# Batched transformer block: modulated symmetric-score attention followed by a feed-forward layer

A Trainium2 kernel in raw Bass, and a series of changes to it. Each change is traced through the code, then its result is given.

The kernel advances one batch per call of `part`: `over_batches` issues `part` for "before", "first", "second", a `Fori` of middle batches, "last" and "after". In each phase every engine works through its own ordered list of steps such as `SC.0` or `MF.1`, and steps marked `+` or `-` belong to the next or the previous batch. SP loads inputs and stores results by DMA, PE forms modulation vectors, scores and products in the PSUM tensors `score`, `col` and `acc`, and DVE and ACT evacuate them and, with Pool, normalise, exponentiate and split values into high and low parts. Semaphores with running counts, such as `scores_read`, `max_done` and `modT_mm`, order the lists against each other. `keep_busy` issues identity matmuls into `score[0][:, 0:P]` whose values are not used.

## The inputs

The reference program's inputs, by name, type and shape:

~~~text
L0_attn_x: float32 [8, 1024, 256]
L0_attn_w_lhs: float32 [1, 1, 256]
L0_attn_w_rhs: float32 [1, 1, 256]
L0_ffn_W1: float32 [256, 1024]
L0_ffn_b1: float32 [1024]
L0_ffn_W2: float32 [1024, 256]
L0_ffn_b2: float32 [256]
L0_c: float32 [8, 256]
L0_wmod: float32 [256, 1536]
~~~

## The kernel

This version passes the check below. Parts that the changes do not touch are left out, as marked.

~~~python
from contextlib import ExitStack
import concourse.bass as bass
from concourse import mybir
F32 = mybir.dt.float32
F32R = mybir.dt.float32r
ALU = mybir.AluOpType
ACT = mybir.ActivationFunctionType
AX = mybir.AxisListType
P = 128
EPS = 1e-5
BEFORE_STEPS = {
    "pe": """
        MA.0+ T0.0+ MF.1+ MF.0+ SA.0+ T0.1+
    """,
    "act": """
        MA.0+ T0.0+ T0.1+
    """,
    "dve": """
        L1.0+ SI.0+ N0.0+ L1.1+ T0.0+ N0.1+ T0.1+
    """,
    "pool": """
        L1.0+ N0.0+ L1.1+ N0.1+
    """,
    "sp": """
    """,
}
FIRST_STEPS = {
    "pe": """
        MF.2 MF.3 SC.0 SC.1 MD.0 SC.2 SC.3 SC.4 SC.5 MB.0 SC.6 SC.7 AU.0 AU.1 AV.0 WR.0 AV.1 MB.1 AV.2 AV.3 AV.4
        AV.5 AV.6 AV.7 TP.0
    """,
    "act": """
        WS.0 N1.0+ EU.0 EU.1 EU.2 EX.0 MC.0 EU.3 L1.0+ EX.1 EX.2 TH.0+ EX.3 N1.1+ EX.4 EX.5 RL.0+ EX.6 N2.0
        EX.7 TH.1+ RL.1+ T2.0
    """,
    "dve": """
        MF.0 WQ.0 SC.0 SC.1 L1.0+ SC.2 GA.0 SC.3 BH.0+ SC.4 SC.5 SU.0 SU.1 SC.6 SC.7 SU.2 SB.0 SB.1 SU.3 SB.2
        L1.1+ AV.0 SB.3 SB.4 AV.1 AV.2 BH.1+ SB.5 AV.3 TH.0+ SB.6 AV.4 SB.7 XG.0 AV.5 AV.6 TH.1+ AV.7 XG.1
        T2.0 VO.0
    """,
    "pool": """
        L1.0+ WS.0 XC.0 WQ.0 L1.1+ XC.1 XC.2 XC.3 L2.0 L2.1
    """,
    "sp": """
        GB.0 SH.0+ AM.0 XT.1+ RH.0+ SH.1+ RH.1+ X0.0+
    """,
}
SECOND_STEPS = {
    "pe": """
        SC.0 SC.1 F.0- SC.2 F.1- SC.3 F.2- SC.4 SC.5 G.0- F.3- F.4- SC.6 F.5- G.1- G.2- SC.7 F.6- G.3- F.7-
        G.4- G.5- G.6- G.7- F.8- F.9- F.10- G.8- F.11- AV.0 AV.1 F.12- F.13- G.9- AV.2 G.10- G.11- F.14- AV.3
        F.15- AV.4 AV.5 G.12- G.13- AV.6 AV.7 G.14- G.15-
    """,
    "act": """
        N2.1- VN.0 F.0- F.1- V.0 F.2- VN.1 F.3- T2.1- F.4- N1.0+ F.5- F.6- V.1 F.7- L1.0+ MP.0 F.8- F.9- EX.0
        SM.0 EX.1 SM.1 F.10- EX.2 F.11- N1.1+ EX.3 SM.2 TH.0+ F.12- MP.1 SM.3 F.13- EX.4 SM.4 EX.5 SM.5 TH.1+
        N2.0 EX.6 SM.6 EX.7 SM.7 F.14- F.15- MC.0 RL.0+ RL.1+ T2.0
# ... lines 58 to 73 left out
STEPS = {
# ... lines 75 to 99 left out
LAST_STEPS = {
# ... lines 101 to 124 left out
AFTER_STEPS = {
# ... lines 126 to 143 left out
    def __init__(self, orders, which, turn_base):
        suffixes = {"-": "prev", "+": "next"}
        self.steps = {}
        for engine, order in orders.items():
            self.steps[engine] = []
            for step in order.split():
                if suffixes.get(step[-1], "this") in which:
                    kind, number = step.rstrip("+-").split(".")
                    self.steps[engine].append((kind, int(number)))
        self.has = which
        self.turn_base = turn_base
        self.turns = [step for step in self.steps["dve"] if step[0] in ("TH", "T2")]
    def turn(self, b, kind, n):
        return self.turn_base(b) + self.turns.index((kind, n))
def phases(NB):
    made = {}
    def add(name, which, turn_base, steps):
        made[name] = Phase(steps, which, turn_base)
        return len(made[name].turns)
# ... lines 163 to 170 left out
def block_kernel(nc, x, w_lhs, w_rhs, W1, b1, W2, b2, cT, wmod, out):
    NB, ROWS, D = x.shape
    FF = W1.shape[1]
    T = ROWS // P
    DK = D // P
    FT = FF // P
    HR = ROWS // 2
    HT = T // 2
    QP = 32
    Q = P // QP
    RING = 3
    VW = D + 2
    VP = D + 4
    assert T == 8 and DK == 2 and FT == 8 and HR == 512 and NB >= 4
    NF = 2 * FT
    first_col = [P * j for j in range(T)]
    first_col[3], first_col[7] = 2 * P, 6 * P
    QCOLS = [(0, 1, 2), (1, 2, 3), (2, 3), (0, 3)]
    UPPER, TURNS = 26, 6
    PACKED = [0, 3, 6, 8]
    MAX_ORDER = [3, 0, 1, 2]
    PH = phases(NB)
    x_rows = x.rearrange("b (h t p) d -> b h p t d", p=P, h=2)
    out_rows = out.rearrange("b (h t p) d -> b h p t d", p=P, h=2)
    mod_rows = nc.dram_tensor("mod_rows", [NB, 4, D], F32, kind="Internal").ap()
    score_blocks = nc.dram_tensor("score_blocks", [2, P, Q * 2 * P], F32, kind="Internal").ap()
    quarter_blocks = nc.dram_tensor("quarter_blocks", [2, P, Q * TURNS * QP], F32, kind="Internal").ap()
    max_rows = nc.dram_tensor("max_rows", [2, P, HT], F32, kind="Internal").ap()
    block_rows = nc.dram_tensor("block_rows", [P, D * HT], F32, kind="Internal").ap()
    with ExitStack() as ctx:
        sb = lambda name, shape, dt=F32: ctx.enter_context(nc.sbuf_tensor(name, shape, dt))
        psum = lambda name, shape: ctx.enter_context(nc.psum_tensor(name, shape, F32))
        sem = lambda name: ctx.enter_context(nc.semaphore(name))
# ... lines 204 to 211 left out
        S = sb("S", [P, T, ROWS])
# ... lines 213 to 219 left out
        with nc.sbuf_tensor("W1_sb", [P, DK, FF], F32) as W1_sb, nc.sbuf_tensor("W2_sb", [P, FT, D], F32) as W2_sb:
            pass
        with nc.sbuf_tensor("stage", [P, 2, Q, HT, 2, QP], F32) as stage, \
                nc.sbuf_tensor("stage_lr", [P, T, P], F32) as stage_lr, nc.sbuf_tensor("soft", [P, RING, T, P], F32) as soft:
            stage_q = [q.rearrange("p a b -> p (a b)")[:, 0:Q * TURNS * QP] for q in (soft[:, RING - 1], stage_lr[:])]
        Phi, Plo = sb("Phi", [P, RING, T, P], F32R), sb("Plo", [P, RING, T, P], F32R)
        with nc.sbuf_tensor("L_first", [P, DK, ROWS], F32) as L_first, nc.sbuf_tensor("R_first", [P, DK, ROWS], F32) as R_first:
# ... lines 227 to 229 left out
        with nc.sbuf_tensor("V_unsplit", [P, T, 2 * VP], F32) as V_unsplit:
            V_first = V_unsplit[:, :, VP:VP + VW]
        V = sb("V", [P, T, 2 * VP], F32R)
# ... lines 233 to 266 left out
        acc = psum("acc", [P, 2, 2, D])
        mod_a_ps = score[1][:, 0:2 * DK * NB]
        mod_b_ps = acc[:, 0, 0, 0:4 * DK * NB]
        by_batch_ps = acc[0:NB * 4 * DK, 1, 0, 0:P]
        max_ps = score[1]
        max_in = [stage[:, 0].rearrange("p u v t r -> p (u v t r)")[:, 0:HR], s_flat[:, at:at + HR]]
        featT_ps = [[col[0][:], col[1][:]], [score[1][:, 0:HR], score[1][:, HR:ROWS]]]
        first_max = [col[0], col[1]]
        first_turn = [score[1][:, 0:HR], score[1][:, HR:ROWS]]
        last_acc = [score[t // 2][:, t % 2 * HR:t % 2 * HR + D] for t in range(HT)]
        av_ps = [score[0][:, 0:VW], score[0][:, HR:HR + VW]]
        c_in, scale_in, bias_in = sem("c_in"), sem("scale_in"), sem("bias_in")
        wmod_a_in, wmod_b_in, w_in = sem("wmod_a_in"), sem("wmod_b_in"), sem("w_in")
        mods_stored = sem("mods_stored")
        ln1_in = sem("ln1_in")
        x_in = [sem("x_in0"), sem("x_in1")]
        scale_mod_in, shift_mod_in, gb_b2_in, gb_in = sem("scale_mod_in"), sem("shift_mod_in"), sem("gb_b2_in"), sem("gb_in")
        stored = [sem("stored0"), sem("stored1")]
        passed = sem("passed")
        const_ready, pool_const = sem("const_ready"), sem("pool_const")
        silu_step, sig_step = sem("silu_step"), sem("sig_step")
        modT_mm, mod_mm, mod_step = sem("modT_mm"), sem("mod_mm"), sem("mod_step")
        row_cols_ready = sem("row_cols_ready")
        modT_ready, mods_ready = sem("modT_ready"), sem("mods_ready")
        w_hi_ready, w_ready = sem("w_hi_ready"), sem("w_ready")
# ... lines 292 to 317 left out
        def wait(eng, semaphore, value):
            if not (isinstance(value, int) and value <= 0):
                eng.wait_ge(semaphore, value)
        def wait_apart(eng, semaphore, value):
            eng.wait_ge(semaphore, value)
            eng.sem_inc(passed, 1)
        def over_batches(eng, part):
            part(-1, PH["before"])
            part(0, PH["first"])
            part(1, PH["second"])
            with eng.Fori(2, NB - 1) as b:
                part(b, PH["middle"])
            part(NB - 1, PH["last"])
            part(NB, PH["after"])
        block = ctx.enter_context(nc.Block())
        @block.sync
        def _(sp):
            sp.sem_inc(stored[1], 16)
            wmod_rows = wmod.rearrange("(k p) n -> p k n", p=P)
            sp.dma_start(x_cur[:, 0:HT, :], x_rows[0, 0]).then_inc(x_in[0], 16)
            sp.dma_start(cT_sb, cT.rearrange("(k p) b -> p k b", p=P)).then_inc(c_in, 16)
            sp.dma_start(wmod_a, wmod_rows[:, :, 0:2 * D]).then_inc(wmod_a_in, 16)
            sp.dma_start(wl[:], w_lhs).then_inc(scale_in, 16)
            sp.dma_start(wr[:], w_rhs).then_inc(scale_in, 16)
            sp.dma_start(x_cur[:, HT:T, :], x_rows[0, 1]).then_inc(x_in[1], 16)
            sp.dma_start(wmod_b, wmod_rows[:, :, 2 * D:6 * D]).then_inc(wmod_b_in, 16)
            sp.dma_start(b1T[:], b1).then_inc(bias_in, 16)
            sp.dma_start(b2T[:], b2).then_inc(bias_in, 16)
            sp.dma_start(W1_sb[:], W1.rearrange("(k p) n -> p k n", p=P)).then_inc(w_in, 16)
            sp.dma_start(W2_sb[:], W2.rearrange("(i p) d -> p i d", p=P)).then_inc(w_in, 16)
            sp.dma_start(ln_t[:], x_rows[1, 0]).then_inc(ln1_in, 16)
            sp.wait_ge(mods_ready, 1)
            sp.dma_start(mod_rows.rearrange("b a (k c) -> (b a k) c", c=P), by_batch).then_inc(mods_stored, 16)
            sp.wait_ge(mods_stored, 16)
            def store_blocks(turn):
                sp.wait_ge(blocks_done, turn + 1)
                sp.dma_start(block_rows, blocks[:]).then_inc(blocks_stored, 16)
            def load_turned(turn, without_dma):
                sp.wait_ge(blocks_stored, 16 * (turn - without_dma) + 16)
                for q in range(Q):
                    cols = slice(q * DK * P, (q + 1) * DK * P)
                    sp.dma_start(blocks[q * QP:(q + 1) * QP, :].rearrange("a (i f) -> a i f", i=Q),
                                 block_rows[:, cols].rearrange("(i a) f -> a i f", a=QP)).then_inc(turned, 16)
            def part(b, ph):
                f = b - 1
                for kind, n in ph.steps["sp"]:
# ... lines 364 to 404 left out
                    elif kind == "MW":
                        sp.wait_ge(max_ready, 2 * b + n - 1)
                        sp.dma_start(max_rows[n], row_max[:, n * HT:(n + 1) * HT]).then_inc(max_stored, 16)
                    elif kind == "MR":
                        sp.wait_ge(max_stored, 16 * (2 * b + n - 1))
                        sp.dma_start(max_in[n], max_rows[n].rearrange("p a -> (p a)").partition_broadcast(P)).then_inc(max_loaded, 16)
                    elif kind == "XT":
                        if n == 1 and ph is not PH["first"]:
                            sp.wait_ge(v_ln, HT * (2 * b + 1))
                        else:
                            sp.wait_ge(blocks_done, ph.turn(b, "TH", 0) + 1 if n == 1 else ph.turn(b, "T2", 1) + 1)
                        sp.dma_start(ln_t[:], x_rows[b + 1, n]).then_inc(ln1_in, 16)
                    elif kind == "X1":
                        sp.wait_ge(xg_done, T // 2 * b)
                        sp.dma_start(x_cur[:, HT:T, :], x_rows[b, 1]).then_inc(x_in[1], 16)
                    elif kind == "X0":
                        sp.wait_ge(xg_done, T // 2 * b + 2)
                        if ph is PH["first"]:
                            sp.wait_ge(ln2_done, 1)
                        sp.dma_start(x_cur[:, 0:HT, :], x_rows[b + 1, 0]).then_inc(x_in[0], 16)
                    elif kind == "O0":
                        sp.wait_ge(out_done, 4 * f + 2)
# ... lines 427 to 446 left out
        def _(pe):
            def wmod_part(kk, m, start, width):
                staged, at = (wmod_a, m * D) if m < 2 else (wmod_b, (m - 2) * D)
                return staged[:, kk, at + start:at + start + width]
            def keep_busy(count):
                for _ in range(count):
                    nc.tensor.matmul(score[0][:, 0:P], ident[:], ident[:], start=True, stop=True)
            def modulation_by_feature(part, modT):
                for k in range(DK):
                    for kk in range(DK):
                        last = nc.tensor.matmul(modT[:, k * NB:(k + 1) * NB], wmod_part(kk, part, k * P, P), siluT[:, kk, :],
                                                start=(kk == 0), stop=(kk == DK - 1))
                return last
            def part(b, ph):
# ... lines 461 to 484 left out
                for kind, n in ph.steps["pe"]:
                    if kind == "SC":
# ... lines 487 to 499 left out
                        else:
                            pe.wait_ge(scores_read, T * b + n - 1)
                        tile = slice(n * P, (n + 1) * P)
                        if ph is PH["first"]:
# ... lines 504 to 512 left out
                            for i in range(at // P):
                                if i == at // P - 1:
                                    pe.wait_ge(scores_read, T * b + i + 1)
                                last = nc.tensor.transpose(score[n % 2][:, i * P:(i + 1) * P], S[:, i, n * P:(n + 1) * P], ident[:])
                            last.then_inc(scores_done, 1)
# ... lines 518 to 561 left out
                                nc.tensor.matmul(o, hid_hi[:, slot, cols], W2lo[:, it, :], start=False, stop=False, skip_group_check=True)
                                if i == NF - 1 and t == 0:
                                    pe.wait_ge(last_lo_done, 1)
                                last = nc.tensor.matmul(o, hid_lo[:, slot, cols], W2hi[:, it, :], start=False, stop=(it == FT - 1), skip_group_check=True)
                            last.then_inc(tile_done, 1)
                    elif kind == "MA":
                        pe.wait_ge(pool_const, 2)
                        keep_busy(16)
                        pe.wait_ge(silu_step, 1)
                        pe.wait_ge(wmod_a_in, 16)
                        for at, m in enumerate((1, 0)):
                            last = modulation_by_feature(m, mod_a_ps[:, at * DK * NB:(at + 1) * DK * NB])
                            if at == 0:
                                keep_busy(1)
                        last.then_inc(modT_mm, 1)
                        keep_busy(1)
                    elif kind == "T0":
                        pe.wait_ge(v_first[n], HT)
                        if n == 1:
                            pe.wait_ge(modT_ready, 2)
                        for kk in range(DK):
                            for t in range(HT):
                                last = nc.tensor.transpose(featT_ps[n][kk][:, t * P:(t + 1) * P], V_first[:, n * HT + t, kk * P:(kk + 1) * P], ident[:])
                            last.then_inc(featT_done, 1)
                        if n == 0:
                            keep_busy(3)
                    elif kind == "SA":
                        pe.wait_ge(l_ready, DK)
                        pe.wait_ge(r_ready, DK)
                        for kk in range(DK):
                            nc.tensor.matmul(score[0][:, 0:HR], L_first[:, kk, 0:P], R_first[:, kk, 0:HR], start=(kk == 0), stop=(kk == DK - 1))
                    elif kind == "MF":
                        pe.wait_ge(wmod_b_in, 16)
                        last = modulation_by_feature((4, 3, 2, 5)[n], mod_b_ps[:, n * DK * NB:(n + 1) * DK * NB])
                        if ph is PH["before"]:
                            keep_busy(1)
                        if n == 3:
                            last.then_inc(modT_mm, 1)
                    elif kind == "MD":
                        pe.wait_ge(row_cols_ready, 1)
                        nc.tensor.transpose(by_batch_ps, row_cols, ident[:]).then_inc(mod_mm, 1)
                    elif kind == "WR":
                        pe.wait_ge(w_ready, 2)
                    elif kind == "MB":
                        pe.wait_ge(scores_read, T * b + HT * (n + 1))
                        for j in range(n * HT, (n + 1) * HT):
                            o = first_max[n][:, j % HT * P:(j % HT + 1) * P]
                            last = nc.tensor.transpose(o, row_max[:, j:j + 1].broadcast_to([P, P]), ident[:])
                        last.then_inc(max_done, 1)
                    elif kind == "TP":
                        pe.wait_ge(ln2_done, 1)
                        for kk in range(DK):
                            for t in range(HT):
                                last = nc.tensor.transpose(first_turn[kk][:, t * P:(t + 1) * P], ln_t[:, t, kk * P:(kk + 1) * P], ident[:])
                            last.then_inc(featT_done if kk == 0 else blocks_done, 1)
                    elif kind == "AU":
                        if n == 0:
                            pe.wait_ge(scores_read, T - 1)
                        pe.wait_ge(exp_upper, n + 1)
                        for t in range(HT):
# ... lines 622 to 648 left out
        def _(act):
# ... lines 650 to 652 left out
            def part(b, ph):
                f = b - 1
                for kind, n in ph.steps["act"]:
                    if kind == "F":
# ... lines 657 to 661 left out
                        if n >= RING:
                            act.wait_ge(acc_done, NF * f + n - RING + 1)
                        nc.scalar.activation(hid_hi[:, n % RING, :], hid[:, n % 2, :], ACT.Copy).then_inc(hid_hi_done, 1)
                    elif kind in ("TH", "T2"):
                        mod = mod_a if kind == "TH" else mod_b
# ... lines 667 to 672 left out
                        if not by_tensor:
                            act.wait_ge(turned, 16 * Q * (turn if ph is PH["first"] else turn - 1) + 16 * Q)
                        for kk in range(DK):
                            wait(act, feat_done, DK * turn + kk - 1)
# ... lines 677 to 680 left out
                            nc.scalar.activation(rows, feature, ACT.Identity, scale=mod[:, kk:kk + 1],
                                                 bias=mod[:, DK + kk:DK + kk + 1]).then_inc(feat_mod, 1)
                            act.wait_ge(feat_mod, DK * turn + kk + 1)
                            if kind == "TH":
                                if n == 0 and kk == 0:
                                    act.wait_ge(scores_done, T * b + T)
                                if ph is PH["first"] and n == 0 and kk == 0:
                                    act.wait_ge(roots_ready, 2)
                                nc.scalar.activation(Lhi[:, kk, cols], featT[:, kk, :], ACT.Copy, scale=root[:, kk:kk + 1])
                                nc.scalar.activation(Rhi[:, kk, cols], featT[:, kk, :], ACT.Copy, scale=root_r[:, kk:kk + 1]).then_inc(feat_hi, 1)
                            else:
                                nc.scalar.activation(h2hi[:, kk, cols], featT[:, kk, :], ACT.Copy).then_inc(feat_hi, 1)
                    elif kind == "MP":
                        act.wait_ge(scores_read, T * b + HT * (n + 1))
                        act.wait_ge(max_loaded, 16 * (2 * b + n - 1))
                        nc.scalar.activation(max_ps[:, n * HR:(n + 1) * HR].rearrange("p (a r) -> p a r", a=HT), max_in[n].rearrange("p (r a) -> p a r", a=HT), ACT.Copy).then_inc(max_done, 1)
                    elif kind == "RL":
                        cols = slice(n * HR, (n + 1) * HR)
                        for kk in range(DK):
                            act.wait_ge(feat_done, DK * ph.turn(b, "TH", n) + kk + 1)
                            nc.scalar.activation(Rlo[:, kk, cols], Llo[:, kk, cols].bitcast(F32), ACT.Copy, scale=sign_r[:, kk:kk + 1]).then_inc(right_lo, 1)
                    elif kind == "WS":
                        act.wait_ge(bias_in, 32)
                        act.wait_ge(w_in, 32)
                        nc.scalar.activation(W1hi[:], W1_sb[:], ACT.Copy).then_inc(w_hi_ready, 1)
                        nc.scalar.activation(W2hi[:], W2_sb[:], ACT.Copy).then_inc(w_hi_ready, 1)
                    elif kind == "L1" and n == 0:
                        nc.scalar.activation(mod_a[:], mod_cols[:, b + 1, 0:2 * DK], ACT.Copy).then_inc(mod_a_ready, 1)
                    elif kind == "MA":
                        act.wait_ge(modT_mm, 1)
                        modT = mod_a_ps.rearrange("p (n b) -> p b n", b=NB)
                        nc.scalar.activation(mod_cols[:, :, 0:DK], modT[:, :, 0:DK], ACT.Identity, bias=1.0).then_inc(modT_ready, 1)
                        nc.scalar.activation(mod_cols[:, :, DK:2 * DK], modT[:, :, DK:2 * DK], ACT.Copy).then_inc(modT_ready, 1)
                        act.wait_ge(modT_ready, 2)
                        act.wait_ge(scale_in, 32)
                        for kk in range(DK):
                            nc.scalar.activation(mod_l[:, kk::DK], mod_cols[:, 0, kk:2 * DK:DK], ACT.Copy, scale=wl[:, kk:kk + 1]).then_inc(mod_l_ready, 1)
                    elif kind == "T0":
                        cols = slice(n * HR, (n + 1) * HR)
# ... lines 720 to 727 left out
                    elif kind == "MC":
                        if ph is PH["first"]:
                            act.wait_ge(modT_ready, 4)
                        nc.scalar.activation(mod_b[:], mod_cols[:, b, 2 * DK:4 * DK], ACT.Copy).then_inc(mod_b_ready, 1)
                    elif kind == "VN":
                        act.wait_ge(x_in[n], 16 * (b + 1))
                        act.wait_ge(ln1_rstd, 2 * b + n + 1)
                        wait(act, v_done, 2 * b + n - 2)
                        for t in range(HT):
                            i = n * HT + t
                            nc.scalar.activation(ln_v[:, t, :], x_cur[:, i, :], ACT.Identity, scale=rs1[:, i:i + 1], bias=nb1[:, i:i + 1]).then_inc(v_mean, 1)
                    elif kind == "V":
                        act.wait_ge(v_ln, HT * (2 * b + n - 1))
                        act.wait_ge(av_done, T * b)
                        nc.scalar.activation(V[:, n * HT:(n + 1) * HT, VP:VP + D], ln_v[:], ACT.Copy).then_inc(v_hi, 1)
                    elif kind == "EX":
                        if ph is PH["first"]:
# ... lines 745 to 753 left out
                    elif kind == "SM":
# ... lines 755 to 759 left out
                        act.wait_ge(av_done, T * b + max(n - RING + 1, 0))
                        nc.scalar.activation(Phi[:, n % RING, :, :], soft[:, n % RING, :, :], ACT.Copy).then_inc(phi_done, 1)
                    elif kind == "N1":
                        act.wait_ge(ln1_rstd, 2 * b + 3 + n)
# ... lines 764 to 767 left out
                    elif kind == "N2":
# ... lines 769 to 771 left out
                        elif "next" in ph.has:
                            act.wait_ge(blocks_done, ph.turn(b, "TH", 1) + 1)
                        else:
                            act.wait_ge(blocks_done, ph.turn(b, "T2", 1) + 1)
                        act.wait_ge(ln2_rstd, 2 * batch + n + 1)
                        for t in range(HT):
# ... lines 778 to 782 left out
        def _(dve):
            V_ = nc.vector
# ... lines 785 to 789 left out
            def silu():
                dve.wait_ge(sig_step, 1)
                V_.tensor_scalar(sig1, sig, 1.0, None, ALU.add).then_inc(sig_step, 1)
                dve.wait_ge(sig_step, 2)
                V_.reciprocal(sig2, sig1).then_inc(sig_step, 1)
                dve.wait_ge(sig_step, 3)
                V_.tensor_tensor(siluT, cT_sb, sig2, ALU.mult).then_inc(silu_step, 1)
            def modulation_by_feature(first, modT):
                modT = modT.rearrange("p (n b) -> p b n", b=NB)
                for n in range(2):
                    V_.tensor_scalar(mod_cols[:, :, (first + n) * DK:(first + n + 1) * DK], modT[:, :, n * DK:(n + 1) * DK],
                                     1.0 - n, None, ALU.add).then_inc(modT_ready, 1)
            def gates():
# ... lines 803 to 817 left out
                V_.tensor_tensor(out[:, 1, :, :], mod[:, 1, :, :], ga, ALU.mult)
                V_.tensor_tensor(out[:, 3, :, :], gb, b2T[:].unsqueeze(2).broadcast_to([P, DK, NB]), ALU.mult).then_inc(row_cols_ready, 1)
            def part(b, ph):
                f = b - 1
                for kind, n in ph.steps["dve"]:
                    if kind == "SC":
# ... lines 824 to 826 left out
                        if ph is PH["first"]:
                            V_.tensor_scalar(S[:, n, :], score[n % 2][:], 1.0, None, ALU.mult, ALU.max,
                                             accum_out=row_max[:, n:n + 1]).then_inc(scores_read, 1)
                            continue
                        h, t = n // HT, n % HT
                        most, width = part_max[:, h, 0, MAX_ORDER[t]:MAX_ORDER[t] + 1], len(QCOLS[t]) * P
                        if h == 1:
                            begin = (UPPER + PACKED[t]) * P
                            V_.tensor_scalar(s_flat[:, begin:begin + width], score[n % 2][:, HR:HR + width], 1.0, None, ALU.mult, ALU.max,
                                             accum_out=most).then_inc(scores_read, 1)
                        elif t < HT - 1:
                            V_.tensor_scalar(s_flat[:, 7 * t * P:7 * t * P + HR + width], score[n % 2][:, 0:HR + width], 1.0, None, ALU.mult, ALU.max,
                                             accum_out=most).then_inc(scores_read, 1)
                        else:
                            V_.tensor_scalar(s_flat[:, 7 * t * P:7 * t * P + HR], score[n % 2][:, 0:HR], 1.0, None, ALU.mult, ALU.max,
                                             accum_out=most)
                            V_.tensor_scalar(s_block[:, 20:26:5, :], score[n % 2][:, HR:HR + width].rearrange("p (c q) -> p c q", q=P), 1.0, None, ALU.mult, ALU.max,
                                             accum_out=part_max[:, h, 3, MAX_ORDER[t]:MAX_ORDER[t] + 1]).then_inc(scores_read, 1)
                    elif kind == "SU":
                        if n == 0:
                            dve.wait_ge(max_done, 1)
                        tile, most = S[:, 0:HT, n * P:(n + 1) * P], first_max[0][:, n * P:(n + 1) * P].unsqueeze(1)
                        V_.tensor_tensor(tile, tile, most.broadcast_to([P, HT, P]), ALU.subtract).then_inc(sub_upper, 1)
                    elif kind == "SB" and ph is PH["first"]:
                        if n == 0:
                            dve.wait_ge(scores_read, T)
                        elif n == HT:
                            dve.wait_ge(max_done, 2)
                        rows = slice(HT if n < HT else 0, T)
                        tile, most = S[:, rows, n * P:(n + 1) * P], first_max[n // HT][:, n % HT * P:(n % HT + 1) * P].unsqueeze(1)
                        V_.tensor_tensor(tile, tile, most.broadcast_to(list(tile.shape)), ALU.subtract).then_inc(sub_done, 1)
                    elif kind == "SB":
                        tile, h, t = soft[:, n % RING, :, :], n // HT, n % HT
                        if t == 0:
                            dve.wait_ge(max_done, 2 * b + h + 1)
                        dve.wait_ge(av_done, T * b + max(n - RING + 1, 0))
                        place = h * HT + MAX_ORDER[t]
                        most = max_ps[:, place * P:(place + 1) * P].unsqueeze(1)
                        by_quarter = lambda ap: ap.rearrange("p v (u r) -> p v u r", u=Q)
                        rows = (slice(0, 4, 3), slice(0, 2), slice(0, 3), slice(1, 4))[t]
                        if h == 0:
                            kept = (s_block[:, 4:21:16, :], s_block[:, 5:12:6, :], s_block[:, 6:19:6, :], s_block[:, 13:26:6, :])[t]
                        else:
                            kept = s_block[:, UPPER:UPPER + 10, :]
                            kept = (kept[:, 0:9:8, :], kept[:, 1:4:2, :], kept[:, 2:7:2, :], kept[:, 5:10:2, :])[t]
                        V_.tensor_tensor(tile[:, h * HT:(h + 1) * HT][:, rows], kept, most.broadcast_to(list(kept.shape)), ALU.subtract)
                        rows, turns = ((slice(1, 3), slice(0, 2)), (slice(2, 4), slice(2, 4)), (slice(3, 4), slice(4, 5)), (slice(0, 1), slice(5, 6)))[t]
                        out = tile[:, h * HT:(h + 1) * HT][:, rows]
                        V_.tensor_tensor(by_quarter(out), turned_q[h][:, turns], by_quarter(most.broadcast_to(list(out.shape))), ALU.subtract)
                        if h == 0:
                            dve.wait_ge(scores_turned[n // 2], 16 * Q * b)
                            V_.tensor_tensor(by_quarter(tile[:, HT:T]), lower[:, n // 2, :, :, n % 2, :].rearrange("p u v r -> p v u r"),
                                             by_quarter(most.broadcast_to([P, HT, P])), ALU.subtract).then_inc(sub_done, 1)
                        else:
                            V_.tensor_tensor(tile[:, 0:HT], s_upper[:, :, t, :], most.broadcast_to([P, HT, P]), ALU.subtract).then_inc(sub_done, 1)
                    elif kind == "ST":
                        dve.wait_ge(scores_read, T * b + n + 1)
                        V_.transpose(stage[:, n // 2, :, :, n % 2, :], s_flat[:, 7 * n * P:7 * n * P + HR].rearrange("p (v u r) -> p u v r", v=HT, r=QP)).then_inc(stage_done, 1)
                    elif kind == "QT":
                        dve.wait_ge(scores_read, T * b + (n + 1) * HT)
                        if n == 0:
                            pairs = s_block[:, 5:26, :].rearrange("p (g m) c -> p g m c", m=7)[:, :, 0:2, :]
# ... lines 889 to 898 left out
                    elif kind == "MX":
# ... lines 900 to 902 left out
                        V_.tensor_reduce(places.rearrange("p j g -> p g j"), turned_q[h].rearrange("p (g j) u r -> p g j u r", j=2), AX.XY, ALU.max).then_inc(parts_done, 1)
                        wait_apart(dve, scores_read, T * b + (h + 1) * HT)
                        if h == 1:
                            wait_apart(dve, left_done, b)
                        dve.wait_ge(parts_done, 2 * b + h - 1)
                        V_.tensor_reduce(row_max[:, h * HT:(h + 1) * HT], part_max[:, h].rearrange("p k a -> p a k"), AX.X, ALU.max).then_inc(max_ready, 1)
                    elif kind == "SM":
                        dve.wait_ge(phi_done, T * (b - 1) + n + 1)
                        V_.tensor_tensor(Plo[:, n % RING, :, :], soft[:, n % RING, :, :],
                                         Phi[:, n % RING, :, :].bitcast(F32), ALU.subtract).then_inc(plo_done, 1)
                    elif kind == "AV":
# ... lines 914 to 923 left out
                        if ph is PH["first"]:
                            V_.tensor_tensor(x_cur[:, n, :], product, x_cur[:, n, :], ALU.add).then_inc(av_read, 1)
                        else:
                            V_.scalar_tensor_tensor(x_cur[:, n, :], product, inv_sum[:], x_cur[:, n, :], ALU.mult, ALU.add).then_inc(av_read, 1)
                        dve.wait_ge(av_read, e)
                        V_.bn_stats(stats[:, n % HT, :], x_cur[:, n, :]).then_inc(x2_stats, 1)
                        wait_apart(dve, x2_stats, e)
                        V_.bn_aggr(mv2[:, n, :], stats[:, n % HT, :]).then_inc(x2_mv, 1)
# ... lines 932 to 939 left out
                    elif kind == "L1":
                        e = HT * (2 * b + 2 + n)
                        wait(dve, ln1_mv, e)
                        if ph is PH["before"]:
                            dve.wait_ge(x_in[n], 16)
                        else:
                            dve.wait_ge(ln1_in, 16 * (2 * b + n + 1))
# ... lines 947 to 954 left out
                    elif kind == "N0":
                        dve.wait_ge(ln1_rstd, n + 1)
                        for i in range(n * HT, n * HT + 2):
                            V_.tensor_scalar(V_first[:, i, 0:D], x_cur[:, i, :], nm1[:, i:i + 1], rs1[:, i:i + 1], ALU.add, ALU.mult).then_inc(v_first[n], 1)
                    elif kind == "T0":
                        cols = slice(n * HR, (n + 1) * HR)
                        if n == 0:
                            dve.wait_ge(modT_ready, 2)
                            dve.wait_ge(scale_in, 32)
                            V_.tensor_tensor(mod_r[:].rearrange("p (n k) -> p n k", k=DK), mod_cols[:, 0, 0:2 * DK].rearrange("p (n k) -> p n k", k=DK),
                                             wr[:].unsqueeze(1).broadcast_to([P, 2, DK]), ALU.mult).then_inc(mod_r_ready, 1)
                            dve.wait_ge(mod_r_ready, 1)
                        for kk in (1, 0):
# ... lines 968 to 1055 left out
        def _(pool):
            G = nc.gpsimd
# ... lines 1058 to 1062 left out
            def statistics(mv, nm, rs, nb, h, eps_done, power_done, rstd_done, count):
                tiles = slice(h * HT, (h + 1) * HT)
                G.tensor_scalar(nm[:, tiles], mv[:, tiles, 0], -1.0, 0.0, ALU.mult, ALU.add)
                G.tensor_scalar(var_eps[:], mv[:, tiles, 1], 1.0, EPS, ALU.mult, ALU.add).then_inc(eps_done, 1)
                pool.wait_ge(eps_done, count)
                G.tensor_tensor(rs[:, tiles], var_eps[:], half_power[:], ALU.pow).then_inc(power_done, 1)
                pool.wait_ge(power_done, count)
                G.tensor_tensor(nb[:, tiles], nm[:, tiles], rs[:, tiles], ALU.mult).then_inc(rstd_done, 1)
# ... lines 1071 to 1121 left out
def kernel(L0_attn_x, L0_attn_w_lhs, L0_attn_w_rhs, L0_ffn_W1, L0_ffn_b1, L0_ffn_W2, L0_ffn_b2, L0_c, L0_wmod):
# ... lines 1123 to 1125 left out
    def by_feature(v):
        return np.ascontiguousarray(np.asarray(v).reshape(-1, P).T)
# ... lines 1128 to 1139 left out
    args = [nc.dram_tensor(name, a.shape, mybir.dt.from_np(a.dtype), kind="ExternalInput").ap() for name, a in arrays.items()]
    out = nc.dram_tensor("out", arrays["x"].shape, F32, kind="ExternalOutput").ap()
# ... lines 1142 to 1145 left out
~~~

## The check

Each version is built for the chip and then run in the instruction-level simulator with its race detector on. The run must end, and the outputs must be finite and agree with the reference within bounds. A version can fail by a data race (a PSUM bank conflict among them), a semaphore race, a deadlock, NaN or inf, wrong values, a read of memory that it has not written, or a refusal by the build. The simulator fills memory that was never written with NaN and refuses most reads of bytes that still belong to an earlier tile.

## Change 1, to the kernel above

~~~diff
--- before.py
+++ after.py
@@ -10,7 +10,7 @@
 EPS = 1e-5
 BEFORE_STEPS = {
     "pe": """
-        MA.0+ T0.0+ MF.1+ MF.0+ SA.0+ T0.1+
+        MA.0+ T0.0+ MF.1+ MF.2+ SA.0+ T0.1+
     """,
     "act": """
         MA.0+ T0.0+ T0.1+
@@ -26,7 +26,7 @@
 }
 FIRST_STEPS = {
     "pe": """
-        MF.2 MF.3 SC.0 SC.1 MD.0 SC.2 SC.3 SC.4 SC.5 MB.0 SC.6 SC.7 AU.0 AU.1 AV.0 WR.0 AV.1 MB.1 AV.2 AV.3 AV.4
+        MF.0 MF.3 SC.0 SC.1 MD.0 SC.2 SC.3 SC.4 SC.5 MB.0 SC.6 SC.7 AU.0 AU.1 AV.0 WR.0 AV.1 MB.1 AV.2 AV.3 AV.4
         AV.5 AV.6 AV.7 TP.0
     """,
     "act": """
@@ -337,10 +337,11 @@
             sp.dma_start(x_cur[:, 0:HT, :], x_rows[0, 0]).then_inc(x_in[0], 16)
             sp.dma_start(cT_sb, cT.rearrange("(k p) b -> p k b", p=P)).then_inc(c_in, 16)
             sp.dma_start(wmod_a, wmod_rows[:, :, 0:2 * D]).then_inc(wmod_a_in, 16)
+            sp.dma_start(x_cur[:, HT:T, :], x_rows[0, 1]).then_inc(x_in[1], 16)
+            sp.dma_start(wmod_b[:, :, 0:2 * D], wmod_rows[:, :, 2 * D:4 * D]).then_inc(wmod_b_in, 16)
             sp.dma_start(wl[:], w_lhs).then_inc(scale_in, 16)
             sp.dma_start(wr[:], w_rhs).then_inc(scale_in, 16)
-            sp.dma_start(x_cur[:, HT:T, :], x_rows[0, 1]).then_inc(x_in[1], 16)
-            sp.dma_start(wmod_b, wmod_rows[:, :, 2 * D:6 * D]).then_inc(wmod_b_in, 16)
+            sp.dma_start(wmod_b[:, :, 2 * D:4 * D], wmod_rows[:, :, 4 * D:6 * D]).then_inc(wmod_b_in, 16)
             sp.dma_start(b1T[:], b1).then_inc(bias_in, 16)
             sp.dma_start(b2T[:], b2).then_inc(bias_in, 16)
             sp.dma_start(W1_sb[:], W1.rearrange("(k p) n -> p k n", p=P)).then_inc(w_in, 16)
@@ -571,10 +572,7 @@
                         pe.wait_ge(wmod_a_in, 16)
                         for at, m in enumerate((1, 0)):
                             last = modulation_by_feature(m, mod_a_ps[:, at * DK * NB:(at + 1) * DK * NB])
-                            if at == 0:
-                                keep_busy(1)
                         last.then_inc(modT_mm, 1)
-                        keep_busy(1)
                     elif kind == "T0":
                         pe.wait_ge(v_first[n], HT)
                         if n == 1:
@@ -584,17 +582,15 @@
                                 last = nc.tensor.transpose(featT_ps[n][kk][:, t * P:(t + 1) * P], V_first[:, n * HT + t, kk * P:(kk + 1) * P], ident[:])
                             last.then_inc(featT_done, 1)
                         if n == 0:
-                            keep_busy(3)
+                            keep_busy(1)
                     elif kind == "SA":
                         pe.wait_ge(l_ready, DK)
                         pe.wait_ge(r_ready, DK)
                         for kk in range(DK):
                             nc.tensor.matmul(score[0][:, 0:HR], L_first[:, kk, 0:P], R_first[:, kk, 0:HR], start=(kk == 0), stop=(kk == DK - 1))
                     elif kind == "MF":
-                        pe.wait_ge(wmod_b_in, 16)
+                        pe.wait_ge(wmod_b_in, 16 if n in (1, 2) else 32)
                         last = modulation_by_feature((4, 3, 2, 5)[n], mod_b_ps[:, n * DK * NB:(n + 1) * DK * NB])
-                        if ph is PH["before"]:
-                            keep_busy(1)
                         if n == 3:
                             last.then_inc(modT_mm, 1)
                     elif kind == "MD":
~~~

The change swaps MF.0 and MF.2, splits the wmod_b load into two DMAs that both increment wmod_b_in, makes MF wait for 16 or 32, and drops keep_busy matmuls. Two things are to be checked: whether all four slices of mod_b_ps are written before MF.3 increments modT_mm, and whether wmod_b_in at 16 means that the first half of wmod_b has landed whole.

`mod_b_ps` has four slices of `DK * NB` columns, one per MF number. PE's lists now give MF.1 and MF.2 in the before phase and MF.0 and MF.3 in the first. MF.3 is still the last of the four, and its final matmul carries `last.then_inc(modT_mm, 1)`; matmuls complete in program order, so all slices are written by then.

SP issues `wmod_b[:, :, 0:2 * D]` and later `wmod_b[:, :, 2 * D:4 * D]` with no wait in between, and both add 16 to `wmod_b_in`. MF.1 comes first of the four: it reads columns D:2D and waits for 16. The Trainium skill, "DMA: Bandwidth & Descriptors", says a DMA's 16 is the sum of separate engine completions and that two in flight on one semaphore can fill each other's count. If eight engines finish both transfers, the count is 16 while eight shares of the first half are still missing. Issue on one queue does not order completion. The wait for 16 in MF.1 can therefore be met by either DMA's increments: a semaphore race, which a chip would suffer too. The waits for 32 are sound.

Verdict: it fails with a semaphore race.

Result: the version failed with a semaphore race.

~~~text
SemaphoreRace: PE (I-492) waits for semaphore $104 wmod_b_in >= 16, which can be met by SP (I-57) (incremented it to 16) and also by SP (I-60) (incremented it to 32): on hardware the wait may pass after either.
~~~

## Change 2, to the kernel above

~~~diff
--- before.py
+++ after.py
@@ -10,7 +10,7 @@
 EPS = 1e-5
 BEFORE_STEPS = {
     "pe": """
-        MA.0+ T0.0+ MF.1+ MF.0+ SA.0+ T0.1+
+        MA.0+ T0.0+ MF.1+ MF.2+ SA.0+ T0.1+
     """,
     "act": """
         MA.0+ T0.0+ T0.1+
@@ -26,7 +26,7 @@
 }
 FIRST_STEPS = {
     "pe": """
-        MF.2 MF.3 SC.0 SC.1 MD.0 SC.2 SC.3 SC.4 SC.5 MB.0 SC.6 SC.7 AU.0 AU.1 AV.0 WR.0 AV.1 MB.1 AV.2 AV.3 AV.4
+        MF.0 MF.3 SC.0 SC.1 MD.0 SC.2 SC.3 SC.4 SC.5 MB.0 SC.6 SC.7 AU.0 AU.1 AV.0 WR.0 AV.1 MB.1 AV.2 AV.3 AV.4
         AV.5 AV.6 AV.7 TP.0
     """,
     "act": """
@@ -276,7 +276,8 @@
         last_acc = [score[t // 2][:, t % 2 * HR:t % 2 * HR + D] for t in range(HT)]
         av_ps = [score[0][:, 0:VW], score[0][:, HR:HR + VW]]
         c_in, scale_in, bias_in = sem("c_in"), sem("scale_in"), sem("bias_in")
-        wmod_a_in, wmod_b_in, w_in = sem("wmod_a_in"), sem("wmod_b_in"), sem("w_in")
+        wmod_a_in, w_in = sem("wmod_a_in"), sem("w_in")
+        wmod_b_in = [sem("wmod_b_in0"), sem("wmod_b_in1")]
         mods_stored = sem("mods_stored")
         ln1_in = sem("ln1_in")
         x_in = [sem("x_in0"), sem("x_in1")]
@@ -337,10 +338,11 @@
             sp.dma_start(x_cur[:, 0:HT, :], x_rows[0, 0]).then_inc(x_in[0], 16)
             sp.dma_start(cT_sb, cT.rearrange("(k p) b -> p k b", p=P)).then_inc(c_in, 16)
             sp.dma_start(wmod_a, wmod_rows[:, :, 0:2 * D]).then_inc(wmod_a_in, 16)
+            sp.dma_start(x_cur[:, HT:T, :], x_rows[0, 1]).then_inc(x_in[1], 16)
+            sp.dma_start(wmod_b[:, :, 0:2 * D], wmod_rows[:, :, 2 * D:4 * D]).then_inc(wmod_b_in[0], 16)
             sp.dma_start(wl[:], w_lhs).then_inc(scale_in, 16)
             sp.dma_start(wr[:], w_rhs).then_inc(scale_in, 16)
-            sp.dma_start(x_cur[:, HT:T, :], x_rows[0, 1]).then_inc(x_in[1], 16)
-            sp.dma_start(wmod_b, wmod_rows[:, :, 2 * D:6 * D]).then_inc(wmod_b_in, 16)
+            sp.dma_start(wmod_b[:, :, 2 * D:4 * D], wmod_rows[:, :, 4 * D:6 * D]).then_inc(wmod_b_in[1], 16)
             sp.dma_start(b1T[:], b1).then_inc(bias_in, 16)
             sp.dma_start(b2T[:], b2).then_inc(bias_in, 16)
             sp.dma_start(W1_sb[:], W1.rearrange("(k p) n -> p k n", p=P)).then_inc(w_in, 16)
@@ -571,10 +573,7 @@
                         pe.wait_ge(wmod_a_in, 16)
                         for at, m in enumerate((1, 0)):
                             last = modulation_by_feature(m, mod_a_ps[:, at * DK * NB:(at + 1) * DK * NB])
-                            if at == 0:
-                                keep_busy(1)
                         last.then_inc(modT_mm, 1)
-                        keep_busy(1)
                     elif kind == "T0":
                         pe.wait_ge(v_first[n], HT)
                         if n == 1:
@@ -584,17 +583,15 @@
                                 last = nc.tensor.transpose(featT_ps[n][kk][:, t * P:(t + 1) * P], V_first[:, n * HT + t, kk * P:(kk + 1) * P], ident[:])
                             last.then_inc(featT_done, 1)
                         if n == 0:
-                            keep_busy(3)
+                            keep_busy(1)
                     elif kind == "SA":
                         pe.wait_ge(l_ready, DK)
                         pe.wait_ge(r_ready, DK)
                         for kk in range(DK):
                             nc.tensor.matmul(score[0][:, 0:HR], L_first[:, kk, 0:P], R_first[:, kk, 0:HR], start=(kk == 0), stop=(kk == DK - 1))
                     elif kind == "MF":
-                        pe.wait_ge(wmod_b_in, 16)
+                        pe.wait_ge(wmod_b_in[n in (0, 3)], 16)
                         last = modulation_by_feature((4, 3, 2, 5)[n], mod_b_ps[:, n * DK * NB:(n + 1) * DK * NB])
-                        if ph is PH["before"]:
-                            keep_busy(1)
                         if n == 3:
                             last.then_inc(modT_mm, 1)
                     elif kind == "MD":
~~~

The change swaps MF.0 and MF.2, splits the wmod_b load into two DMAs with a semaphore each, moves the second x_cur load earlier, and drops several keep_busy matmuls. Two things are to be checked: whether wmod_b_in[n in (0, 3)] selects the half of wmod_b that each MF step reads, and whether all four slices of mod_b_ps are written before MF.3 increments modT_mm.

`(4, 3, 2, 5)[n]` and `(m - 2) * D` place MF.0 at columns 2D:3D of `wmod_b`, MF.1 at D:2D, MF.2 at 0:D and MF.3 at 3D:4D. `n in (0, 3)` is True for MF.0 and MF.3, giving element 1, whose only DMA writes `2 * D:4 * D`. For MF.1 and MF.2 it is False, giving element 0, whose only DMA writes `0:2 * D`. Each element is raised by 16 and awaited at 16, so the count cannot be made up from the other half's completions.

PE runs MF.1 and MF.2 in the before phase and MF.0 and MF.3 in the first, so each number occurs once and MF.3 stays last. The slices `n * DK * NB:(n + 1) * DK * NB` are disjoint, and each accumulation closes before the next starts. SA.0 and T0.1, which run between, write `score[0]` and `score[1]`, while `mod_b_ps` lies in `acc`. The Trainium skill, "TensorE: Matmul & The Clock Gate", states that matmuls complete in program order. MF.3's increment of `modT_mm` therefore follows all four slices.

Verdict: it passes the check.

Result: the version passed the check.

## Change 3, to the kernel above

~~~diff
--- before.py
+++ after.py
@@ -571,10 +571,7 @@
                         pe.wait_ge(wmod_a_in, 16)
                         for at, m in enumerate((1, 0)):
                             last = modulation_by_feature(m, mod_a_ps[:, at * DK * NB:(at + 1) * DK * NB])
-                            if at == 0:
-                                keep_busy(1)
                         last.then_inc(modT_mm, 1)
-                        keep_busy(1)
                     elif kind == "T0":
                         pe.wait_ge(v_first[n], HT)
                         if n == 1:
@@ -593,8 +590,6 @@
                     elif kind == "MF":
                         pe.wait_ge(wmod_b_in, 16)
                         last = modulation_by_feature((4, 3, 2, 5)[n], mod_b_ps[:, n * DK * NB:(n + 1) * DK * NB])
-                        if ph is PH["before"]:
-                            keep_busy(1)
                         if n == 3:
                             last.then_inc(modT_mm, 1)
                     elif kind == "MD":
~~~

The change removes the keep_busy(1) calls from the MA and MF steps and leaves the step orders, DMAs and waits as they were. Two things are to be checked: whether no later step reads what the removed matmuls wrote to score[0][:, 0:P], and whether the remaining waits alone order the writes to mod_a_ps and mod_b_ps against their readers.

The removed calls multiply `ident` by `ident` into `score[0][:, 0:P]` with `start=True, stop=True`. After MA.0, T0.0, MF.1 and MF.0, the next step on PE to use `score[0]` is SA.0, which writes `score[0][:, 0:HR]` with `start=(kk == 0)`; its first matmul overwrites those 512 columns whatever they held. T0.1 writes `score[1]`. No step takes a value from the removed products, and `keep_busy(16)` and `keep_busy(3)` remain.

`keep_busy` contains no wait and no `then_inc`, and it does not assign `last`, so every count stays. MA still waits for `silu_step` 1 and `wmod_a_in` 16 and raises `modT_mm` to 1 from its last modulation matmul; ACT reads `mod_a_ps` behind `act.wait_ge(modT_mm, 1)`, and T0.1 overwrites that part of `score[1]` after `modT_ready` 2. MF still waits for `wmod_b_in` 16, and MF.3 raises `modT_mm` to 2, with MF.1, MF.0 and MF.2 before it in PE's order. Matmuls complete in that order, so `mod_b_ps` is whole at that increment without the fillers.

Verdict: it passes the check.

Result: the version passed the check.
